# Relational graph layer followed by a top-2 mixture of 16 experts

A Trainium2 kernel in Tile, and a series of changes to it. Each change is traced through the code, then its result is given.

The kernel normalises 640 padded node rows, multiplies them by a self weight and by eight relation weights in each of two directions, and keeps the relation rows in the DRAM tables `h_tab`. Edges are sorted into 88 chunks of 128 per direction; for each chunk an indirect DMA from the GpSimd queue fills a `gin` tile `g`, VectorE builds a 0/1 tile `to` that serves up to four chunks, and TensorE accumulates their product into a PSUM tile `m`. The generators in `adding` are advanced chunk by chunk through `add`, interleaved with the routing steps in `tiles`, and the last chunk of a node tile calls `finish`, which adds the residual, normalises, and writes `hn_rows` and `out`. Routing picks two of 16 experts per token; quarter rows of `hn_rows` are gathered by slot, passed through the gate, up and down matmuls, and added to their destination rows by indirect DMAs. The framework derives the semaphores from tile accesses, and a tile keeps its pool slot until its last traced reader is done.

## The inputs

The reference program's inputs, by name, type and shape:

~~~text
x: float32 [625, 512]
src: int32 [10625]
dst: int32 [10625]
edge_type_8: int32 [10625]
L0_gnn_W_self: float32 [512, 512]
L0_gnn_b_self: float32 [512]
L0_gnn_W_rel: float32 [16, 512, 512]
L0_gnn_b_rel: float32 [16, 512]
L0_ffn_router_w: float32 [16, 512]
L0_ffn_gate_w: float32 [16, 512, 1024]
L0_ffn_up_w: float32 [16, 512, 1024]
L0_ffn_down_w: float32 [16, 1024, 512]
~~~

## The kernel

This version passes the check below. Parts that the changes do not touch are left out, as marked.

~~~python
from contextlib import ExitStack, nullcontext
from itertools import chain, islice
import concourse.bass as bass
import concourse.tile as tile
from concourse import mybir
from concourse.bass import ds, ts
from concourse._compat import with_exitstack
F32 = mybir.dt.float32
BF16 = mybir.dt.bfloat16
F16 = mybir.dt.float16
I32 = mybir.dt.int32
U32 = mybir.dt.uint32
AF = mybir.ActivationFunctionType
ALU = mybir.AluOpType
AX = mybir.AxisListType
ET = mybir.EngineType
P = 128
N = 625
NT = 5
NP = NT * P
E = 10625
EC = 84
EP = EC * P
D = 512
KD = D // P
R = 8
NX = 16
F = 1024
KF = F // P
EPS = 1e-5
STAGES = ((8,), (4, 7, 8))
CAPS = (((18, 18, 18, 18, 16),), ((8, 8, 8, 8, 7), (7, 7, 7, 7, 6), (3, 3, 3, 3, 3)))
NCH = 88
NOSLOT = 120 * P
AHEAD = 20
HP = P // 2
Q = 32
NQ = P // Q
HQ = F // NQ
NS, SU, SA = 2, 3, 2
RANKS = (4, 6, 3, 1)
ORDER = [13, 0, 10, 1, 11, 2, 12, 4, 5, 3, 6, 7, 8, 9]
C4, C3, C5, C2 = 0, 4 * RANKS[2], 4 * RANKS[2] + 3 * RANKS[1], 4 * RANKS[2] + 3 * RANKS[1] + 5
NU = C2 + 2 * RANKS[0]
NOV = (2 * N) // P + NX
SG = 6
CG = 4
AWAY = 4096.0
# ... lines 49 to 65 left out
):
    nc = tc.nc
    PSUM = bass.MemoryType.PSUM
    dram = ctx.enter_context(tc.tile_pool(name="dram", bufs=1, space=bass.MemoryType.DRAM))
    const = ctx.enter_context(tc.tile_pool(name="const", bufs=1))
    small = ctx.enter_context(tc.tile_pool(name="small", bufs=2))
    ract = ctx.enter_context(tc.tile_pool(name="ract", bufs=1))
    wts = [ctx.enter_context(tc.tile_pool(name="wts0", bufs=1))]
    right = ctx.enter_context(ExitStack())
    pg = ctx.enter_context(tc.tile_pool(name="pg", bufs=4, space=PSUM))
    pr = ctx.enter_context(tc.tile_pool(name="pr", bufs=2, space=PSUM))
    py = ctx.enter_context(tc.tile_pool(name="py", bufs=2, space=PSUM))
    gnn = ctx.enter_context(ExitStack())
    act = gnn.enter_context(tc.tile_pool(name="act", bufs=1))
    h_tab = [dram.tile([R * NP, D], F32, name=f"h_tab{d}") for d in range(2)]
    hn_rows = dram.tile([NP, D], F32, name="hn_rows")
    xs = act.tile([P, NT, D], F32, name="xs")
    for j in range(NT):
        nc.sync.dma_start(xs[:, j, :], x[ts(j, P), :])
    src_i = const.tile([P, EC], I32, name="src_i")
    dst_i = const.tile([P, EC], I32, name="dst_i")
    rel_i = const.tile([P, EC], I32, name="rel_i")
# ... lines 88 to 90 left out
    rw = const.tile([P, KD, NX], F32, name="rw")
    for k in range(KD):
        nc.scalar.dma_start(rw[ts(k, Q)], router_w[ts(k, P), :].rearrange("(q i) e -> i q e", i=Q))
    diff = const.tile([P, P], I32, name="diff")
    nc.gpsimd.iota(diff, pattern=[[1, P]], base=0, channel_multiplier=-1)
    ident = const.tile([P, P], F32, name="ident")
    nc.vector.tensor_scalar(ident, diff, 0.0, None, op0=ALU.is_equal)
    before = const.tile([P, P], BF16, name="before")
    nc.vector.tensor_scalar(before, diff, 0.0, None, op0=ALU.is_gt)
    ones = const.tile([P, P], BF16, name="ones")
    nc.vector.memset(ones, 1.0)
    count_i = const.tile([P, P], I32, name="count_i")
    nc.gpsimd.iota(count_i, pattern=[[1, P]], base=0, channel_multiplier=0)
    count_f = const.tile([P, P], F32, name="count_f")
    nc.vector.tensor_copy(count_f, count_i)
    count_h = const.tile([P, P], F16, name="count_h")
    nc.vector.tensor_copy(count_h, count_i)
    zeros = const.tile([P, D], F32, name="zeros")
    nc.vector.memset(zeros, 0.0)
    def parts(row):
        return row.rearrange("p (q k i) -> p k q i", q=NQ, i=Q)
    def layernorm(o, xs, tiles, of=None):
        n = len(tiles)
        mv = small.tile([P, n, 2], F32, name="mv")
        for i, j in enumerate(tiles):
            st = small.tile([P, 6], F32, name="st")
            nc.vector.bn_stats(st, xs[:, j, :])
            nc.vector.bn_aggr(mv[:, i, :], st)
        var = small.tile([P, n], F32, name="var")
        nc.vector.tensor_scalar(var, mv[:, :, 1], EPS, None, op0=ALU.add)
        root = small.tile([P, n], F32, name="root")
        nc.scalar.activation(root, var, AF.Sqrt)
        r0 = small.tile([P, n], F32, name="r0")
        nc.vector.reciprocal(r0, root)
        t0 = small.tile([P, n], F32, name="t0")
        nc.vector.tensor_tensor(t0, r0, r0, ALU.mult)
        nc.vector.tensor_tensor(t0, t0, var, ALU.mult)
        nc.vector.tensor_scalar(t0, t0, -0.5, 1.5, op0=ALU.mult, op1=ALU.add)
        r1 = small.tile([P, n], F32, name="r1")
        nc.vector.tensor_tensor(r1, r0, t0, ALU.mult)
        for i, j in enumerate(tiles):
            to, row = o[:, j, :], xs[:, j, :]
            if of:
                to, row = of(to), row.rearrange("p (k q i) -> p k q i", q=NQ, i=Q)
            nc.vector.tensor_scalar(
                to, row, mv[:, i, 0:1], r1[:, i : i + 1],
                op0=ALU.subtract, op1=ALU.mult,
            )
    valid = ract.tile([P, 1], F32, name="valid")
    nc.vector.tensor_scalar(valid, diff[:, 0:1], float(-(N - (NT - 1) * P)), None, op0=ALU.is_gt)
    count_v = ract.tile([P, NX], F32, name="count_v")
    nc.vector.tensor_scalar(count_v, count_f[:, :NX], 1.0, valid, op0=ALU.add, op1=ALU.mult)
    nc.vector.tensor_scalar(count_v, count_v, -1.0, None, op0=ALU.add)
    quarter_i = ract.tile([P, 1], I32, name="quarter_i")
    nc.vector.tensor_scalar(quarter_i, diff[:, 0:1], -1.0, None, op0=ALU.mult)
    nc.vector.tensor_scalar(quarter_i, quarter_i, 5, None, op0=ALU.logical_shift_right)
    quarter = ract.tile([P, 1], F32, name="quarter")
    nc.vector.tensor_scalar(quarter, quarter_i, float(-NQ), None, op0=ALU.add)
    half = ract.tile([P, 1], F32, name="half")
    nc.vector.tensor_scalar(half, diff[:, 0:1], float(-HP), None, op0=ALU.is_le)
    told = ract.tile([P, NT, 2, 5], BF16, name="told")
    token_i = ract.tile([P, NT], I32, name="token_i")
# ... lines 153 to 159 left out
    bits = ract.tile([P, NT], I32, name="bits")
# ... lines 161 to 164 left out
    step_f = ract.tile([P, SU + 1], F32, name="step_f")
    nc.vector.tensor_scalar(step_f, count_f[:, : SU + 1], float(Q), None, op0=ALU.mult)
    token_4 = ract.tile([P, NT], F32, name="token_4")
    nc.vector.tensor_scalar(token_4, token_i, float(NQ), None, op0=ALU.mult)
    tie = ract.tile([P, NX], F32, name="tie")
    nc.vector.tensor_scalar(tie, count_f[:, :NX], float(NS), 65536.0, op0=ALU.is_lt, op1=ALU.mult)
    nc.vector.tensor_tensor(tie, tie, count_f[:, :NX], ALU.add)
    slot_q = const.tile([P, NQ, Q], BF16, name="slot_q")
    nc.vector.tensor_copy(slot_q, count_f[:, None, :Q].to_broadcast([P, NQ, Q]))
    n_again = const.tile([1, 1], I32, name="n_again")
    early = []
    def load_expert(e, queue=None):
        pool = wts[0]
        wts.append(wts.pop(0))
        wgu = pool.tile([P, KD, 2, F], F32, name="wgu")
        wd = pool.tile([P, KF, D], F32, name="wd")
        for t, w in ((wgu[:, :, 0, :], gate_w), (wgu[:, :, 1, :], up_w), (wd, down_w)):
            s = w[e] if isinstance(e, int) else w[ds(e, 1)].rearrange("o k f -> (o k) f")
            behind = tc.issue_after(early.pop(0)) if early else nullcontext()
            with behind:
                (queue or nc.sync).dma_start(t, s.rearrange("(k p) f -> p k f", p=P))
        return wgu, wd
    agg = act.tile([P, NT * D], F32, name="agg")
    with gnn:
        sorting = right.enter_context(ExitStack())
        gw = sorting.enter_context(tc.tile_pool(name="gw", bufs=2, side="right"))
        gsort = sorting.enter_context(tc.tile_pool(name="gsort", bufs=2, side="right"))
        goh = gnn.enter_context(tc.tile_pool(name="goh", bufs=3))
        messages = gnn.enter_context(ExitStack())
        gact = messages.enter_context(tc.tile_pool(name="gact", bufs=1))
        gin = messages.enter_context(tc.tile_pool(name="gin", bufs=AHEAD))
        loads = []
        def load_w(w, b):
            wt = gw.tile([P, KD, D], F32, name="wt")
            load = nc.sync.dma_start(wt, w.rearrange("(k p) o -> p k o", p=P))
            loads.append(load.ins)
            bt = gw.tile([P, D], F32, name="bt")
            nc.sync.dma_start(bt, b[None, :].to_broadcast([P, D]))
            return wt, bt
        ws, bs = load_w(w_self, b_self)
        xn = agg.rearrange("p (j d) -> p j d", j=NT)
        layernorm(xn, xs, range(NT))
        xT = gw.tile([P, KD, NP], F32, name="xT", bufs=1)
        for j in range(NT):
            pT = pr.tile([P, KD, P], F32, name="pT")
# ... lines 210 to 212 left out
        def linear(wt, j):
            o = pg.tile([P, D], F32, name="o", tag="gu")
            for k in range(KD):
                nc.tensor.matmul(o, xT[:, k, ts(j, P)], wt[:, k, :], start=(k == 0), stop=(k == KD - 1))
            return o
        for j in range(NT):
            nc.vector.tensor_tensor(agg[:, ts(j, D)], linear(ws, j), bs, ALU.add)
        def relation(d, r):
            wt, bt = load_w(w_rel[d * R + r], b_rel[d * R + r])
            for j in range(NT):
                hs = goh.tile([P, D], F32, name="hs", bufs=3)
                nc.vector.tensor_tensor(hs, linear(wt, j), bt, ALU.add)
                nc.scalar.dma_start(h_tab[d][r * NP + j * P : r * NP + (j + 1) * P, :], hs)
                yield
        missed = gact.tile([P, 2], F32, name="missed")
        found = [
            (gact.tile([P, NCH], I32, name="rows", tag=f"rows{d}"), gact.tile([P, NCH], F32, name="node", tag=f"node{d}"))
            for d in range(2)
        ]
        def sort(d):
            key, other = (src_i, dst_i) if d == 0 else (dst_i, src_i)
            rows, node = found[d]
            row = gsort.tile([P, EC], I32, name="row")
            nc.vector.scalar_tensor_tensor(row, rel_i, float(NP), other, op0=ALU.mult, op1=ALU.add)
            def bits(i, what, by, name, dtype=F32):
                t = gsort.tile([P, EC], I32, name="bits")
                nc.vector.tensor_scalar(t, i, by, None, op0=what)
                o = gsort.tile([P, EC], dtype, name=name)
                nc.vector.tensor_copy(o, t)
                return o
# ... lines 243 to 245 left out
            vals = gsort.tile([P, EC, 2], F16, name="vals")
            hi = gsort.tile([P, EC], I32, name="bits")
# ... lines 248 to 252 left out
            real = gsort.tile([P, EC], F32, name="real")
            nc.vector.tensor_scalar(real, key, float(N), None, op0=ALU.is_lt)
            cell = gsort.tile([P, EC], F32, name="cell")
            nc.vector.scalar_tensor_tensor(cell, real, -8.0, bucket, op0=ALU.mult, op1=ALU.add)
            slot = gsort.tile([P, EC], F32, name="slot")
            yield
            base = 0
            for g, caps in enumerate(CAPS[d]):
                now = cell
                if len(CAPS[d]) > 1:
                    now = gsort.tile([P, EC], F32, name="now")
# ... lines 264 to 268 left out
                    if g > 0:
                        took = gsort.tile([P, EC], F32, name="took")
                        nc.vector.tensor_scalar(took, slot, 0.0, 8.0, op0=ALU.is_lt, op1=ALU.mult)
                        nc.vector.tensor_tensor(now, took, now if STAGES[d][g] < R else cell, ALU.add)
                hot = gsort.tile([P, NT, EC], F32, name="hot", bufs=1)
                upto = gsort.tile([P, NT, EC], F32, name="upto", bufs=1)
# ... lines 275 to 279 left out
                total = gsort.tile([P, NT], BF16, name="total")
                nc.vector.tensor_copy(total, upto[:, :, EC - 1])
                pc = pr.tile([P, NT], F32, name="pc", tag="pT")
                nc.tensor.matmul(pc, before, total, start=True, stop=True)
                off = gsort.tile([P, NT], F32, name="off")
# ... lines 285 to 296 left out
                into = slot if g == 0 else gsort.tile([P, EC], F32, name="into")
# ... lines 298 to 301 left out
            none = gsort.tile([P, EC], F32, name="none")
            nc.vector.scalar_tensor_tensor(none, slot, 0.0, real, op0=ALU.is_equal, op1=ALU.mult)
            nc.vector.tensor_reduce(missed[:, d : d + 1], none, AX.X, ALU.max)
            slot_i = gsort.tile([P, EC], I32, name="slot_i")
# ... lines 306 to 309 left out
            ps = py.tile([P, 2, NCH], F32, name="ps", tag="y")
            for g in range(EC // SG):
                cs = ts(g, SG)
                at = gsort.tile([P, SG, P], F16, name="at")
# ... lines 314 to 319 left out
                oc = gsort.tile([P, SG, NCH], F16, name="oc")
# ... lines 321 to 326 left out
                val = gsort.tile([P, SG, 2, NCH], F16, name="val")
# ... lines 328 to 337 left out
            got = gsort.tile([P, 2, NCH], F32, name="got")
            nc.scalar.copy(got, ps)
            low_i = gsort.tile([P, NCH], I32, name="low_i")
            nc.vector.tensor_copy(low_i, got[:, 1, :])
            part = gsort.tile([P, NCH], I32, name="part")
# ... lines 343 to 349 left out
        for d in range(2):
            c = 0
            for g, caps in enumerate(CAPS[d]):
                for j, cap in enumerate(caps):
                    plan.append((d, STAGES[d][g], c, cap, j))
                    c += cap
        def chunks(p):
            return [(p[0], p[2] + i) for i in range(p[3])]
        cell = {(p[0], p[1], p[4]): chunks(p) for p in plan}
        one, two = STAGES[1][:2]
        own_cells = [(j, cell[0, R, j]) for j in range(NT)] + [(j, cell[1, one, j]) for j in range(NT - 2)]
        own_cells.append((0, cell[1, two, 0]))
        early_of = [[], cell[1, two, 1], cell[1, two, 2]] + [cell[1, one, j] + cell[1, two, j] for j in (3, 4)]
        late = [cell[1, R, j] for j in range(NT)]
        relations_of = {(d, c): n for d, n, c0, cap, _ in plan for c in range(c0, c0 + cap)}
        e3, e4 = early_of[3:]
        order = [dc for _, cs in own_cells for dc in cs] + early_of[1] + early_of[2] + e3[:3]
        order += late[0] + e3[3:6] + late[1] + e3[6:11] + late[2] + e3[11:] + late[3] + e4 + late[4]
        order = [(d, relations_of[d, c], c) for d, c in order]
        assert len(set(order)) == 2 * NCH
        fetched = {}
        def gather(count):
            for _ in range(count):
                d, n, c = order.pop(0)
                g = gin.tile([P, D], F32, name="g")
                nc.gpsimd.indirect_dma_start(
                    out=g, out_offset=None, in_=h_tab[d][: n * NP, :],
                    in_offset=bass.IndirectOffsetOnAxis(ap=found[d][0][:, c : c + 1], axis=0),
                )
                fetched[d, c] = g
        def collect(cells, pool, tag, done, onto=False):
            for j, chunks in cells:
                m = pool.tile([P, D], F32, name="m", tag=tag)
                if onto:
                    nc.tensor.matmul(m, ident, agg[:, ts(j, D)], start=True, stop=False)
                places = []
                for i, (d, c) in enumerate(chunks):
                    while (d, c) not in fetched:
                        gather(1)
                    if not places:
                        n = 1
                        while n < CG and chunks[i + n : i + n + 1] == [(d, c + n)]:
                            n += 1
                        to = goh.tile([P, CG, P], F32, name="to")
                        nc.vector.tensor_tensor(
                            to[:, :n],
                            count_f[:, None, :].to_broadcast([P, n, P]),
                            found[d][1][:, c : c + n, None].to_broadcast([P, n, P]),
                            ALU.is_equal,
                        )
                        places = [to[:, k, :] for k in range(n)]
                    nc.tensor.matmul(
                        m, places.pop(0), fetched.pop((d, c)),
                        start=(i == 0 and not onto), stop=(i == len(chunks) - 1),
                    )
                    if i == len(chunks) - 1:
                        done(j, m)
                    yield
        def added(j, m):
            nc.vector.tensor_tensor(agg[:, ts(j, D)], agg[:, ts(j, D)], m, ALU.add)
        pieces = chain(sort(0), sort(1))
        next(pieces)
# ... lines 412 to 414 left out
        for _ in pieces:
            pass
        missed_b = gsort.tile([P, 2], BF16, name="missed_b")
        nc.vector.tensor_copy(missed_b, missed)
        pc = pr.tile([P, 2], F32, name="pc", tag="pT")
        nc.tensor.matmul(pc, ones, missed_b, start=True, stop=True)
        again = gsort.tile([1, 1], F32, name="again")
        nc.vector.tensor_reduce(again, pc[0:1, :], AX.X, ALU.max)
        nc.vector.tensor_scalar(n_again, again, 1.0, None, op0=ALU.min)
        cells = collect(own_cells, py, "y", added)
        def among(relations, n):
            tiles = chain.from_iterable(relation(1, r) for r in relations)
            n_tiles = len(relations) * NT
            for i, _ in enumerate(tiles):
                for _ in islice(cells, (i + 1) * n // n_tiles - i * n // n_tiles):
                    pass
# ... lines 431 to 439 left out
        wts.insert(0, right.enter_context(tc.tile_pool(name="wts1", bufs=1, side="right")))
        hn = agg.rearrange("p (j d) -> p j d", j=NT)
        lg = ract.tile([P, NT, NX], F32, name="lg")
        top = ract.tile([P, NT, 8], F32, name="top")
        idx = ract.tile([P, NT, 8], U32, name="idx")
        hot2 = ract.tile([P, NT, 2, NX], F32, name="hot2")
        mask = ract.tile([P, NT, NX], BF16, name="mask")
        mine0 = ract.tile([P, 2 * NT, SU, NS], BF16, name="mine0")
        tok0 = ract.tile([P, 2 * NT, SU, NS], F16, name="tok0")
        get0 = ract.tile([P, SU, NS], I32, name="get0")
        token0 = ract.tile([P, SU, NS], F32, name="token0")
        at = ract.tile([P, 2 * NT, P], BF16, name="at")
        place = py.tile([P, NT + 2, NX], F32, name="place", tag="y")
        pw0 = py.tile([P, SU, NS], F32, name="pw0", tag="y")
        def finish(j, m, xs=xs, hn=hn):
            nc.vector.scalar_tensor_tensor(xs[:, j, :], m, 0.0, xs[:, j, :], op0=ALU.max, op1=ALU.add)
            layernorm(hn, xs, [j], parts)
            nc.scalar.dma_start(hn_rows[ts(j, P), :], hn[:, j, :])
            nc.scalar.dma_start(out[ts(j, P), :], xs[:, j, :])
        def across(j, hn, goh):
            pT = pr.tile([P, KD, P], F32, name="pT")
            for k in range(KD):
                nc.tensor.transpose(pT[:, k, :], hn[:, j, ts(k, P)], ident)
            hT = goh.tile([P, KD, P], F32, name="hT", bufs=2)
            nc.scalar.copy(hT, pT)
            return hT
        def route(j, hT):
            pl = pr.tile([P, NX], F32, name="pl", tag="pT")
            for k in range(KD):
                nc.tensor.matmul(pl, hT[:, k, :], rw[:, k, :], start=(k == 0), stop=(k == KD - 1))
            nc.vector.tensor_copy(lg[:, j, :], pl)
            nc.vector.max(top[:, j, :], lg[:, j, :])
            nc.vector.max_index(idx[:, j, :], top[:, j, :], lg[:, j, :])
            nc.vector.tensor_tensor(
                hot2[:, j],
                (count_f if j < NT - 1 else count_v)[:, None, :NX].to_broadcast([P, 2, NX]),
                idx[:, j, :2, None].to_broadcast([P, 2, NX]),
                ALU.is_equal,
            )
            nc.vector.tensor_tensor(mask[:, j], hot2[:, j, 0], hot2[:, j, 1], ALU.add)
        def placed(j, place):
            for i in range(j):
                nc.tensor.matmul(place[:, j, :], ones, mask[:, i, :], start=(i == 0), stop=False)
            nc.tensor.matmul(place[:, j, :], before, mask[:, j, :], start=(j == 0), stop=True)
        def place_of(j, place):
            own = small.tile([P, 2, NX], F32, name="own")
            nc.vector.tensor_tensor(
                own, hot2[:, j], place[:, j, None, :].to_broadcast([P, 2, NX]), ALU.mult
            )
            own_f = small.tile([P, 2], F32, name="own_f")
            nc.vector.tensor_reduce(own_f, own, AX.X, ALU.add)
            own_i = small.tile([P, 2], I32, name="own_i")
            nc.vector.tensor_copy(own_i, own_f)
            nc.vector.tensor_scalar(own_i, own_i, Q - 1, None, op0=ALU.bitwise_and)
            in_unit = small.tile([P, 2], F32, name="in_unit")
            nc.vector.tensor_copy(in_unit, own_i)
            nc.vector.tensor_tensor(
                at[:, 2 * j : 2 * j + 2, :],
                slot_q.rearrange("p q t -> p (q t)")[:, None, :].to_broadcast([P, 2, P]),
                in_unit[:, :, None].to_broadcast([P, 2, P]),
                ALU.is_equal,
            )
            return own_f
        def fixed(j, own_f):
            past = small.tile([P, 2, SU + 1], F32, name="past")
            nc.vector.tensor_tensor(
                past,
                own_f[:, :, None].to_broadcast([P, 2, SU + 1]),
                step_f[:, None, :].to_broadcast([P, 2, SU + 1]),
                ALU.is_ge,
            )
            nc.vector.tensor_tensor(past[:, :, :SU], past[:, :, :SU], past[:, :, 1:], ALU.subtract)
            pairs = slice(2 * j, 2 * j + 2)
            nc.vector.tensor_tensor(
                mine0[:, pairs],
                past[:, :, :SU, None].to_broadcast([P, 2, SU, NS]),
                hot2[:, j, :, None, :NS].to_broadcast([P, 2, SU, NS]),
                ALU.mult,
            )
            nc.vector.tensor_scalar(tok0[:, pairs], mine0[:, pairs], token_4[:, j : j + 1], None, op0=ALU.mult)
        def told_first(units, pairs, all):
            for c in range(*pairs):
                nc.tensor.matmul(
                    pw0[:, units, :], at[:, c, :], tok0[:, c, units, :], start=(c == 0), stop=(c == all - 1)
                )
        def get_first(units, tiles):
            nc.vector.tensor_scalar(get0[:, units], pw0[:, units], quarter, 0.0, op0=ALU.add, op1=ALU.max)
            for s in range(NS):
                for g in range(SU)[units]:
                    nc.gpsimd.indirect_dma_start(
                        out=xb0[:, g, s, :], out_offset=None, in_=hn_quarters[: tiles * P * NQ],
                        in_offset=bass.IndirectOffsetOnAxis(ap=get0[:, g, s : s + 1], axis=0),
                    )
        def shift_first(place):
            nc.vector.tensor_tensor(
                place[:, NT - 1 : NT + 1, :NS], place[:, NT - 1 : NT + 1, :NS],
                unused[:, None, :].to_broadcast([P, 2, NS]), ALU.subtract,
            )
        def pairs_of_all(place):
            for i in range(NT):
                nc.tensor.matmul(place[:, NT, :], ones, mask[:, i, :], start=(i == 0), stop=(i == NT - 1))
        def turned(xb, xbT=None):
            if xbT is None:
                xbT = work.tile([P, KD, Q], F32, name="xbT", bufs=4)
            nc.vector.transpose(xbT, xb.rearrange("p (k t) -> p k t", t=Q))
            return xbT
        def gate_up(wgu, xbT):
            o = pg.tile([P, D], F32, name="o", tag="gu")
            for k in range(KD):
                last = gate_up_of(k, o, wgu, xbT)
            return o, last
        def gate_up_of(k, o, wgu, xbT):
            for c in range(NQ):
                last = nc.tensor.matmul(
                    o[ts(c, Q), :].rearrange("p (s m i) -> p s m i", s=2, i=Q),
                    xbT[:, k, :],
                    wgu[:, k].rearrange("p s (m c i) -> p s m c i", c=NQ, i=Q)[:, :, :, c, :],
                    start=(k == 0), stop=(k == KD - 1),
                )
            return last.ins
        def gated(o, weight, hidT, g):
            sil = work.tile([P, HQ], F32, name="sil")
            nc.scalar.activation(sil, o[:, :HQ], AF.Silu)
            hid = work.tile([P, HQ], F32, name="hid")
            if weight is None:
                nc.vector.tensor_tensor(hid, sil, o[:, HQ:], ALU.mult)
            else:
                nc.vector.scalar_tensor_tensor(hid, sil, weight, o[:, HQ:], op0=ALU.mult, op1=ALU.mult)
            return nc.vector.transpose(hidT[:, :, ts(g, Q)], hid.rearrange("p (m t) -> p m t", t=Q)).ins
        def hidden(n):
            t = work.tile([P, KF, P], F32, name="hidT", bufs=3)
            return t if n == NQ else t.rearrange("p k t -> p (k t)")[:, : KF * n * Q].rearrange("p (k t) -> p k t", k=KF)
        def down(wd, hidT, n, add, weight=None):
            y = py.tile([P, D], F32, name="y")
            ys = work.tile([P, D], F32, name="ys")
# ... lines 575 to 590 left out
            nc.gpsimd.indirect_dma_start(
                out=to, in_=ys[:rows, :width], in_offset=None,
                out_offset=bass.IndirectOffsetOnAxis(ap=add[:rows], axis=0),
                bounds_check=NP * D // width - 1, oob_is_err=False, compute_op=ALU.add,
            )
        hn_quarters = hn_rows.rearrange("n (q d) -> (n q) d", q=NQ)
        xb0 = ract.tile([P, SU, NS, P], F32, name="xb0")
        unused = ract.tile([P, NS], F32, name="unused")
        adding = [collect([(j, early_of[j] + late[j])], pg, "gu", finish, onto=True) for j in range(NT)]
        def add(j, n):
            for _ in islice(adding[j], n):
                pass
        def rest(j):
            hT = across(j, hn, goh)
            yield
            route(j, hT)
            yield
            placed(j, place)
            yield
            fixed(j, place_of(j, place))
            if j < NT - 1:
                told_first(slice(0, SA), (2 * j, 2 * j + 2), 2 * NT - 2)
            else:
                told_first(slice(SA, SU), (2 * j, 2 * j + 2), 2 * NT)
            yield
        tiles = [rest(j) for j in range(NT)]
        add(1, 7)
        add(2, 7)
        add(0, 3)
        add(3, 3)
        weights = [weights0, load_expert(1, nc.scalar)]
        add(3, 3)
        for j, of in enumerate(((3, 3), (3, 3), (4, 4))):
            next(tiles[j])
            add(j + 1, 3)
            next(tiles[j])
            add(of[0], 3)
            next(tiles[j])
            add(of[1], (2, 1, 1)[j])
            next(tiles[j])
        for n in (2, 2, 1):
            next(tiles[3])
            add(4, n)
        next(tiles[3])
        get_first(slice(0, SA), NT - 1)
        told_first(slice(SA, SU), (0, 2 * NT - 2), 2 * NT)
        def begun(e, g, xbT=None):
            o = pg.tile([P, D], F32, name="o", tag="gu")
            return o, weights[e][0], turned(xb0[:, g, e, :], xbT)
        xbT0 = ract.tile([P, 2, KD, Q], F32, name="xbT0")
        add(4, 6)
        o00, o01 = (begun(0, g, xbT0[:, g]) for g in range(2))
        add(4, 1)
        messages.close()
        work = right.enter_context(tc.tile_pool(name="work", bufs=2, side="right"))
        mact = right.enter_context(tc.tile_pool(name="mact", bufs=1, side="right"))
        for i in range(NT - 1):
            nc.tensor.matmul(place[:, NT + 1, :NS], ones, mask[:, i, :NS], start=(i == 0), stop=(i == NT - 2))
        nc.vector.tensor_scalar(
            unused, place[:, NT + 1, :NS], float(SA * Q), float(SA * Q), op0=ALU.min, op1=ALU.subtract
        )
        hidT0 = [hidden(SU) for _ in range(NS)]
        def steps(ks, o):
            for k in ks:
                last = gate_up_of(k, *o)
            return last
        steps(range(KD), o00)
        next(tiles[4])
    with ExitStack() as moe:
        wts.insert(0, moe.enter_context(tc.tile_pool(name="wts2", bufs=1)))
        steps((0, 1), o01)
        gated(o00[0], None, hidT0[0], 0)
        next(tiles[4])
        steps((2, 3), o01)
        o10, o11 = begun(1, 0), begun(1, 1)
        next(tiles[4])
        pairs_of_all(place)
        shift_first(place)
        steps((0, 1), o10)
        next(tiles[4])
        get_first(slice(SA, SU), NT)
        steps((2, 3), o10)
        steps(range(KD), o11)
        gated(o01[0], None, hidT0[0], 1)
        def fetch(get):
            xb = work.tile([P, P], F32, name="xb", bufs=10)
            nc.gpsimd.indirect_dma_start(
                out=xb, out_offset=None, in_=hn_quarters,
                in_offset=bass.IndirectOffsetOnAxis(ap=get, axis=0),
            )
            return xb
        def rows_to_add(token, name):
            n = token.shape[1]
            row = mact.tile([P, n], F32, name=f"row{name}")
            nc.vector.tensor_scalar(row, token, 0.0, AWAY, op0=ALU.is_equal, op1=ALU.mult)
            nc.vector.tensor_tensor(row, row, token, ALU.add)
            nc.vector.tensor_scalar(row, row, -1.0, None, op0=ALU.add)
            return row
        def by_slot(add, row, step, n):
            for g in range(n):
                nc.vector.tensor_copy(
                    add[ts(g, Q), :], row[ts(g, Q), :].rearrange("p (i s) -> p i s", s=step)[:, :, g]
                )
        def summed(who, name):
            n = who.shape[1]
            weight = mact.tile([P, n], F32, name=f"weight{name}")
            nc.vector.tensor_tensor(weight, who[:, :, 0], who[:, :, 1], ALU.add)
            nc.vector.tensor_tensor(weight, weight, who[:, :, 2], ALU.add)
            return weight
        def softmax():
            low = mact.tile([P, NT], F32, name="low")
            nc.vector.tensor_tensor(low, top[:, :, 1], top[:, :, 0], ALU.subtract)
            ex = mact.tile([P, NT], F32, name="ex")
            nc.scalar.activation(ex, low, AF.Exp)
            den = mact.tile([P, NT], F32, name="den")
            nc.vector.tensor_scalar(den, ex, 1.0, None, op0=ALU.add)
            wt2 = mact.tile([P, NT, 2], F32, name="wt2")
# ... lines 708 to 714 left out
        def row(name):
            return mact.tile([P, NX], F32, name=name)
        key = row("key")
        nc.vector.scalar_tensor_tensor(key, place[:, NT, :], float(NX), tie, op0=ALU.mult, op1=ALU.add)
        less = mact.tile([P, NX, NX], F32, name="less")
# ... lines 720 to 727 left out
        turn = mact.tile([1, NX, NX], F32, name="turn")
# ... lines 729 to 737 left out
        whose_f = mact.tile([1, NX], F32, name="whose_f")
        nc.vector.tensor_reduce(whose_f, turn, AX.X, ALU.add)
        whose = mact.tile([1, NX], I32, name="whose")
# ... lines 741 to 746 left out
        past = 512.0
        for first, units, a, b in (
            (r3, 1, 1.0, C3 - 3 * r3 - C2),
            (r4, 1, 1.0, C4 - 4 * r4 - C3 + 3 * r3),
            (r5, 1, 0.0, C5 - C4 - 4 * (r5 - r4)),
            (NX - NS, SU - 5, 0.0, past),
        ):
            nc.vector.tensor_scalar(t, rank, float(first), None, op0=ALU.is_ge)
            nc.vector.scalar_tensor_tensor(cap, t, float(units * Q), cap, op0=ALU.mult, op1=ALU.add)
            if a:
                nc.vector.scalar_tensor_tensor(t, rank, float(b), t, op0=ALU.add, op1=ALU.mult)
                nc.vector.tensor_tensor(start, start, t, ALU.add)
            else:
                nc.vector.scalar_tensor_tensor(start, t, float(b), start, op0=ALU.mult, op1=ALU.add)
        nc.vector.tensor_scalar(start, start, float(Q), None, op0=ALU.mult)
        def each(v):
            return v[:, None, :].to_broadcast([P, NT, NX])
        def units_of(place, cap, start):
            over, t = row("over"), row("t")
            over_i = mact.tile([P, NX], I32, name="over_i")
            nc.vector.tensor_tensor(t, place[:, NT, :], cap, ALU.subtract)
            nc.vector.tensor_scalar(over_i, t, 0.0, float(P - 1), op0=ALU.max, op1=ALU.add)
            nc.vector.tensor_scalar(over_i, over_i, 7, None, op0=ALU.logical_shift_right)
            ends, jump = row("ends"), row("jump")
            nc.vector.tensor_copy(over, over_i)
            nc.vector.tensor_tensor_scan(ends, over, zeros[:, :NX], 0.0, op0=ALU.add, op1=ALU.add)
            nc.vector.tensor_tensor(jump, ends, over, ALU.subtract)
            nc.vector.tensor_scalar(jump, jump, float(P), float(NU * Q), op0=ALU.mult, op1=ALU.add)
            nc.vector.tensor_tensor(jump, jump, cap, ALU.subtract)
            nc.vector.tensor_tensor(jump, jump, start, ALU.subtract)
            slot = mact.tile([P, NT, NX], F32, name="slot")
            nc.vector.tensor_tensor(slot, place[:, :NT, :], each(cap), ALU.is_ge)
            nc.vector.tensor_tensor(slot, slot, each(jump), ALU.mult)
            nc.vector.tensor_tensor(slot, slot, each(start), ALU.add)
            nc.vector.tensor_tensor(slot, slot, place[:, :NT, :], ALU.add)
            pick = mact.tile([P, NT, 2, NX], F32, name="pick")
            for i in range(2):
                nc.vector.tensor_tensor(pick[:, :, i], hot2[:, :, i], slot, ALU.mult)
            slot_f = mact.tile([P, 2 * NT], F32, name="slot_f")
            nc.vector.tensor_reduce(slot_f, pick.rearrange("p j i e -> p (j i) e"), AX.X, ALU.add)
            slot_i = mact.tile([P, 2 * NT], I32, name="slot_i")
            nc.vector.tensor_copy(slot_i, slot_f)
            nc.vector.tensor_scalar(slot_i, slot_i, 5, None, op0=ALU.logical_shift_right)
            side = mact.tile([P, 2 * NT], F32, name="side")
            nc.vector.tensor_copy(side, slot_i)
            return side, ends
        gated(o11[0], None, hidT0[1], 1)
        o02, o12 = begun(0, 2), begun(1, 2)
        steps(range(KD), o02)
        last = steps(range(KD), o12)
        side, ends = units_of(place, cap, start)
        def of_units(unit, n, name):
            mine = mact.tile([P, 2 * NT, n], BF16, name=f"mine{name}")
            nc.vector.tensor_tensor(
                mine,
                count_f[:, None, :n].to_broadcast([P, 2 * NT, n]),
                unit[:, :, None].to_broadcast([P, 2 * NT, n]),
                ALU.is_equal,
            )
            return mine
        def table(mine, what, pw, name):
            n, m = mine.shape[2], what.shape[3]
            val = mact.tile([P, 2 * NT, n, m], BF16, name=f"val{name}")
            nc.vector.tensor_tensor(
                val,
                mine[:, :, :, None].to_broadcast([P, 2 * NT, n, m]),
                what.rearrange("p j i q -> p (j i) q")[:, :, None, :].to_broadcast([P, 2 * NT, n, m]),
                ALU.mult,
            )
            for c in range(2 * NT):
                mm = nc.tensor.matmul(pw, at[:, c, :], val[:, c], start=(c == 0), stop=(c == 2 * NT - 1))
            return mm.ins
        def rows_to_get(who, name):
            n = who.shape[1]
            token = mact.tile([P, n], F32, name=f"token{name}")
            nc.vector.scalar_tensor_tensor(
                token, who[:, :, 0], 8.0, who[:, :, 1], op0=ALU.mult, op1=ALU.add
            )
            piece = mact.tile([P, n], F32, name=f"piece{name}")
            nc.vector.tensor_scalar(piece, token, float(NQ), quarter, op0=ALU.mult, op1=ALU.add)
            get = mact.tile([P, n], I32, name=f"get{name}")
            nc.vector.tensor_scalar(get, piece, 0.0, None, op0=ALU.max)
            return token, get
        mine = of_units(side, NU, "")
        pw = py.tile([P, NU, 2], F32, name="pw", tag="y")
        with tc.issue_after(last):
            table(mine, told[:, :, :, :2], pw, "_t")
        who = mact.tile([P, NU, 2], F32, name="who")
# ... lines 835 to 839 left out
        pv0 = pr.tile([P, SU * NS, 3], F32, name="pv0", tag="pT")
        table(mine0.rearrange("p c g s -> p c (g s)"), told[:, :, :, 2:], pv0, "_0")
        who0 = mact.tile([P, SU * NS, 3], F32, name="who0")
# ... lines 843 to 846 left out
        add0 = mact.tile([P, NS], I32, name="add0")
        by0 = mact.tile([P, NS], F32, name="by0")
# ... lines 849 to 851 left out
        pw_w = pr.tile([P, NU, 3], F32, name="pw_w", tag="pT")
        table(mine, told[:, :, :, 2:], pw_w, "_w")
        who_w = mact.tile([P, NU, 3], F32, name="who_w")
# ... lines 855 to 861 left out
        for n, c, e in ((4, C4, C3), (3, C3, C5 + 3), (2, C5 + 3, NU)):
            adds[n] = mact.tile([P, (e - c) // n], I32, name=f"adds{n}")
# ... lines 864 to 882 left out
        def fetch_next():
            if columns:
                u = columns.pop(0)
                rows.append(fetch(get_i[:, u : u + 1]))
# ... lines 887 to 890 left out
        for r, c, n in blocks:
# ... lines 892 to 899 left out
            for g in range(n):
# ... lines 901 to 904 left out
                fetch_next()
            if waiting is not None:
                down(*waiting)
            i = (c - first[n]) // n
            waiting = (wd, hidT, n, adds[n][:, i : i + 1])
        down(*waiting)
        n_more = mact.tile([1, 1], I32, name="n_more")
        owner_i = mact.tile([1, NOV], I32, name="owner_i")
        unit = mact.tile([P, 2 * NT], F32, name="unit")
        def blocks_past(side, ends):
            nc.vector.tensor_copy(n_more, ends[0:1, NX - 1 : NX])
            later = mact.tile([1, NOV, NX], F32, name="later")
# ... lines 917 to 922 left out
            owner = mact.tile([1, NOV], F32, name="owner")
# ... lines 924 to 926 left out
        def all_again():
            room = wts[0].tile([P, KD, 2, F], F32, name="wgu").rearrange("p k s f -> p (k s f)")
# ... lines 929 to 931 left out
            ws = wts[0].tile([P, KF, D], F32, name="wd")
# ... lines 933 to 938 left out
            for j in range(NT):
                pT = pr.tile([P, KD, P], F32, name="pT")
# ... lines 941 to 943 left out
            for j in range(NT):
                o = pg.tile([P, D], F32, name="o", tag="gu")
# ... lines 946 to 948 left out
            with tc.For_i(0, EC, 1) as c:
                for d, key, other in ((0, src_i, dst_i), (1, dst_i, src_i)):
                    message = work.tile([P, 1], I32, name="message")
# ... lines 952 to 954 left out
                    node = work.tile([P, 1], F32, name="node")
                    nc.vector.tensor_copy(node, key[:, ds(c, 1)])
                    g = work.tile([P, D], F32, name="ys")
# ... lines 958 to 961 left out
                    for j in range(NT):
                        to = work.tile([P, P], F32, name="xb", bufs=10)
                        nc.vector.tensor_scalar(to, count_f, float(j * P), node, op0=ALU.add, op1=ALU.is_equal)
                        m = py.tile([P, D], F32, name="m", tag="y")
                        nc.tensor.matmul(m, to, g, start=True, stop=True)
                        nc.vector.tensor_tensor(hn[:, j, :], hn[:, j, :], m, ALU.add)
            place = py.tile([P, NT + 1, NX], F32, name="place", tag="y")
# ... lines 969 to 978 left out
        with tc.issue_after(last_hid):
            blocks_past(side, ends)
            n_rest = mact.tile([1, 1], I32, name="n_rest")
            nc.vector.tensor_tensor(n_rest, n_more, n_again, ALU.add)
            nc.vector.tensor_scalar(n_rest, n_rest, 1.0, None, op0=ALU.min)
        def loops(n, most, why):
            v = nc.values_load(n, min_val=0, max_val=most, skip_runtime_bounds_check_because=why)
            return tc.For_i(0, v, 1)
        with loops(n_rest, 1, "0 or 1"):
            with loops(n_again, 1, "0 or 1"):
                all_again()
            with loops(n_more, NOV, "the blocks past each expert's slots, of 2 * 625 pairs") as b:
# ... lines 991 to 995 left out
                pw = py.tile([P, NQ, 5], F32, name="pw", tag="y")
                table(of_units(unit, NQ, "_b"), told, pw, "_b")
                nc.vector.tensor_scalar(unit, unit, float(-NQ), None, op0=ALU.add)
                who = mact.tile([P, NQ, 5], F32, name="who_b")
# ... lines 1000 to 1002 left out
                add = mact.tile([P, 1], I32, name="add_b")
# ... lines 1004 to 1009 left out
def kernel(x, src, dst, edge_type_8, L0_gnn_W_self, L0_gnn_b_self, L0_gnn_W_rel, L0_gnn_b_rel,
# ... lines 1011 to 1014 left out
    def edges(a, fill):
        a = np.asarray(a)
        return np.concatenate([a, np.full(EP - E, fill, a.dtype)]).reshape(P, EC)
# ... lines 1018 to 1034 left out
    args = [
        nc.dram_tensor(k, v.shape, mybir.dt.from_np(v.dtype), kind="ExternalInput").ap()
        for k, v in arrays.items()
    ]
    args.append(nc.dram_tensor("out_0", (NP, D), F32, kind="ExternalOutput").ap())
# ... lines 1040 to 1044 left out
~~~

## The check

Each version is built for the chip and then run in the instruction-level simulator with its race detector on. The run must end, and the outputs must be finite and agree with the reference within bounds. A version can fail by a data race (a PSUM bank conflict among them), a semaphore race, a deadlock, NaN or inf, wrong values, a read of memory that it has not written, or a refusal by the build. The simulator fills memory that was never written with NaN and refuses most reads of bytes that still belong to an earlier tile. Tile gives a tile its slot at its first write; tiles of one tag take their slots in the order in which the code first writes them, while other ready work may be reordered; a deadlock over slots is found when the kernel is built.

## Change 1, to the kernel above

This one passes the check and is taken as given; some later changes start from it.

~~~diff
--- before.py
+++ after.py
@@ -8,6 +8,7 @@
 F32 = mybir.dt.float32
 BF16 = mybir.dt.bfloat16
 F16 = mybir.dt.float16
+F32R = mybir.dt.float32r
 I32 = mybir.dt.int32
 U32 = mybir.dt.uint32
 AF = mybir.ActivationFunctionType
@@ -32,7 +33,7 @@
 CAPS = (((18, 18, 18, 18, 16),), ((8, 8, 8, 8, 7), (7, 7, 7, 7, 6), (3, 3, 3, 3, 3)))
 NCH = 88
 NOSLOT = 120 * P
-AHEAD = 20
+AHEAD = 14
 HP = P // 2
 Q = 32
 NQ = P // Q
@@ -173,7 +174,7 @@
     nc.vector.tensor_copy(slot_q, count_f[:, None, :Q].to_broadcast([P, NQ, Q]))
     n_again = const.tile([1, 1], I32, name="n_again")
     early = []
-    def load_expert(e, queue=None):
+    def load_expert(e):
         pool = wts[0]
         wts.append(wts.pop(0))
         wgu = pool.tile([P, KD, 2, F], F32, name="wgu")
@@ -182,7 +183,7 @@
             s = w[e] if isinstance(e, int) else w[ds(e, 1)].rearrange("o k f -> (o k) f")
             behind = tc.issue_after(early.pop(0)) if early else nullcontext()
             with behind:
-                (queue or nc.sync).dma_start(t, s.rearrange("(k p) f -> p k f", p=P))
+                nc.sync.dma_start(t, s.rearrange("(k p) f -> p k f", p=P))
         return wgu, wd
     agg = act.tile([P, NT * D], F32, name="agg")
     with gnn:
@@ -390,7 +391,7 @@
                         n = 1
                         while n < CG and chunks[i + n : i + n + 1] == [(d, c + n)]:
                             n += 1
-                        to = goh.tile([P, CG, P], F32, name="to")
+                        to = goh.tile([P, CG, P], F32R, name="to")
                         nc.vector.tensor_tensor(
                             to[:, :n],
                             count_f[:, None, :].to_broadcast([P, n, P]),
@@ -398,10 +399,13 @@
                             ALU.is_equal,
                         )
                         places = [to[:, k, :] for k in range(n)]
-                    nc.tensor.matmul(
-                        m, places.pop(0), fetched.pop((d, c)),
-                        start=(i == 0 and not onto), stop=(i == len(chunks) - 1),
-                    )
+                    g, at = fetched.pop((d, c)), places.pop(0)
+                    hi = goh.tile([P, D], F32R, name="hi")
+                    nc.scalar.copy(hi, g)
+                    lo = goh.tile([P, D], F32R, name="lo")
+                    nc.vector.tensor_tensor(lo, g, hi, ALU.subtract)
+                    nc.tensor.matmul(m, at, hi, start=(i == 0 and not onto), stop=(i == len(chunks) - 1))
+                    pass
                     if i == len(chunks) - 1:
                         done(j, m)
                     yield
@@ -455,7 +459,7 @@
             nc.vector.scalar_tensor_tensor(xs[:, j, :], m, 0.0, xs[:, j, :], op0=ALU.max, op1=ALU.add)
             layernorm(hn, xs, [j], parts)
             nc.scalar.dma_start(hn_rows[ts(j, P), :], hn[:, j, :])
-            nc.scalar.dma_start(out[ts(j, P), :], xs[:, j, :])
+            nc.sync.dma_start(out[ts(j, P), :], xs[:, j, :])
         def across(j, hn, goh):
             pT = pr.tile([P, KD, P], F32, name="pT")
             for k in range(KD):
@@ -618,7 +622,7 @@
         add(2, 7)
         add(0, 3)
         add(3, 3)
-        weights = [weights0, load_expert(1, nc.scalar)]
+        weights = [weights0, load_expert(1)]
         add(3, 3)
         for j, of in enumerate(((3, 3), (3, 3), (4, 4))):
             next(tiles[j])
@@ -761,7 +765,7 @@
         nc.vector.tensor_scalar(start, start, float(Q), None, op0=ALU.mult)
         def each(v):
             return v[:, None, :].to_broadcast([P, NT, NX])
-        def units_of(place, cap, start):
+        def units_of(place, cap, start, between=None):
             over, t = row("over"), row("t")
             over_i = mact.tile([P, NX], I32, name="over_i")
             nc.vector.tensor_tensor(t, place[:, NT, :], cap, ALU.subtract)
@@ -778,7 +782,10 @@
             nc.vector.tensor_tensor(slot, place[:, :NT, :], each(cap), ALU.is_ge)
             nc.vector.tensor_tensor(slot, slot, each(jump), ALU.mult)
             nc.vector.tensor_tensor(slot, slot, each(start), ALU.add)
-            nc.vector.tensor_tensor(slot, slot, place[:, :NT, :], ALU.add)
+            added = nc.vector.tensor_tensor(slot, slot, place[:, :NT, :], ALU.add)
+            if between is not None:
+                with tc.issue_after(added.ins):
+                    between()
             pick = mact.tile([P, NT, 2, NX], F32, name="pick")
             for i in range(2):
                 nc.vector.tensor_tensor(pick[:, :, i], hot2[:, :, i], slot, ALU.mult)
@@ -791,10 +798,14 @@
             nc.vector.tensor_copy(side, slot_i)
             return side, ends
         gated(o11[0], None, hidT0[1], 1)
-        o02, o12 = begun(0, 2), begun(1, 2)
+        o02 = begun(0, 2)
         steps(range(KD), o02)
-        last = steps(range(KD), o12)
-        side, ends = units_of(place, cap, start)
+        o12 = []
+        def last_unit():
+            o12.append(begun(1, 2))
+            o12.append(steps(range(KD), o12[0]))
+        side, ends = units_of(place, cap, start, last_unit)
+        o12, last = o12
         def of_units(unit, n, name):
             mine = mact.tile([P, 2 * NT, n], BF16, name=f"mine{name}")
             nc.vector.tensor_tensor(
~~~

## Change 2, on top of change 1

~~~diff
--- before.py
+++ after.py
@@ -391,7 +391,7 @@
                         n = 1
                         while n < CG and chunks[i + n : i + n + 1] == [(d, c + n)]:
                             n += 1
-                        to = goh.tile([P, CG, P], F32R, name="to")
+                        to = goh.tile([P, CG, P], F32, name="to")
                         nc.vector.tensor_tensor(
                             to[:, :n],
                             count_f[:, None, :].to_broadcast([P, n, P]),
@@ -399,13 +399,10 @@
                             ALU.is_equal,
                         )
                         places = [to[:, k, :] for k in range(n)]
-                    g, at = fetched.pop((d, c)), places.pop(0)
-                    hi = goh.tile([P, D], F32R, name="hi")
-                    nc.scalar.copy(hi, g)
-                    lo = goh.tile([P, D], F32R, name="lo")
-                    nc.vector.tensor_tensor(lo, g, hi, ALU.subtract)
-                    nc.tensor.matmul(m, at, hi, start=(i == 0 and not onto), stop=(i == len(chunks) - 1))
-                    pass
+                    nc.tensor.matmul(
+                        m, places.pop(0), fetched.pop((d, c)),
+                        start=(i == 0 and not onto), stop=(i == len(chunks) - 1),
+                    )
                     if i == len(chunks) - 1:
                         done(j, m)
                     yield
~~~

The change returns the message sums to float32, multiplying the gathered tile `g` directly by `to` and dropping `hi` and `lo`, while `AHEAD` stays at 14. Two things are to be checked: whether 14 `gin` slots suffice when each `g` is held until its matmul rather than its copies, and whether every matmul accumulating into `m` has operands of matching type and correct start and stop flags.

`order` lists the 119 chunks of `own_cells` as `collect` takes them, so `while (d, c) not in fetched` gathers each just before its matmul. Later it runs ahead once: `e3[:3]` stands before `late[0]`, so `add(0, 3)` gathers three chunks of tile 3 first, and the next `add(3, 3)` takes them. The printed calls thus need 4 of 14 slots. The `to` tiles have 3 slots, and at most two are unfinished: the part-used group of `adding[3]` and the current one. Every matmul that frees a `g` can therefore run. Dropping `hi` and `lo` only shrinks `goh`.

`to` and `g` are both F32, as are `ident` and `agg`. With `onto`, the `ident` matmul carries `start=True` and the first chunk does not; without it, `i == 0` starts. Only the last chunk stops. Each `m` is 512 F32 values, one 2 KiB bank. The Trainium skill's page "PSUM — Partial Sum Buffer" states that a starting matmul clears bits in its own bank only, so no other group disturbs the sum.

Verdict: it passes the check.

Result: the version passed the check.

## Change 3, on top of change 1

~~~diff
--- before.py
+++ after.py
@@ -782,10 +782,7 @@
             nc.vector.tensor_tensor(slot, place[:, :NT, :], each(cap), ALU.is_ge)
             nc.vector.tensor_tensor(slot, slot, each(jump), ALU.mult)
             nc.vector.tensor_tensor(slot, slot, each(start), ALU.add)
-            added = nc.vector.tensor_tensor(slot, slot, place[:, :NT, :], ALU.add)
-            if between is not None:
-                with tc.issue_after(added.ins):
-                    between()
+            nc.vector.tensor_tensor(slot, slot, place[:, :NT, :], ALU.add)
             pick = mact.tile([P, NT, 2, NX], F32, name="pick")
             for i in range(2):
                 nc.vector.tensor_tensor(pick[:, :, i], hot2[:, :, i], slot, ALU.mult)
@@ -798,14 +795,10 @@
             nc.vector.tensor_copy(side, slot_i)
             return side, ends
         gated(o11[0], None, hidT0[1], 1)
-        o02 = begun(0, 2)
+        o02, o12 = begun(0, 2), begun(1, 2)
         steps(range(KD), o02)
-        o12 = []
-        def last_unit():
-            o12.append(begun(1, 2))
-            o12.append(steps(range(KD), o12[0]))
-        side, ends = units_of(place, cap, start, last_unit)
-        o12, last = o12
+        last = steps(range(KD), o12)
+        side, ends = units_of(place, cap, start)
         def of_units(unit, n, name):
             mine = mact.tile([P, 2 * NT, n], BF16, name=f"mine{name}")
             nc.vector.tensor_tensor(
~~~

The change traces `begun(1, 2)` and its matmuls before `units_of` again, instead of inside it behind the instruction `added`. Two things are to be checked: whether the `gu` slot of `pg` and the `xbT` slot that `o12` takes are released by work that does not wait on `o12`, and whether `last` still names a matmul that can precede those of `table` without a cycle.

`pg` has 4 `gu` slots, and the first-round units take them as `o00`, `o01`, `o10`, `o11`, `o02`, `o12`. The readers of `o00` and `o01` are the activation and the multiply inside `gated(o00[0], None, hidT0[0], 0)` and `gated(o01[0], None, hidT0[0], 1)`, both traced earlier and fed by `weights[0]` and `xbT0` alone. With those two slots back, the other four units fit together. `o00` and `o01` use `xbT0` from `ract`, so `begun(1, 0)`, `begun(1, 1)`, `begun(0, 2)` and `begun(1, 2)` are the first four users of the tag with `bufs=4`, and the `xbT` of `o12` waits for no release.

`last` is still what `steps(range(KD), o12)` returns, the final matmul instruction. Its operands are `weights[1][0]` and the transpose of `xb0[:, 2, 1, :]`, filled by `get_first(slice(SA, SU), NT)`. `units_of`, `mine` and `table` are traced later and feed neither. `tc.issue_after(last)` puts the ten matmuls of `table` behind it, a forward edge only. The dropped edge merely held the VectorE transpose behind `added`; its data dependence on `xb0` remains.

Verdict: it passes the check.

Result: the version passed the check.

## Change 4, to the kernel above

~~~diff
--- before.py
+++ after.py
@@ -363,8 +363,8 @@
         late = [cell[1, R, j] for j in range(NT)]
         relations_of = {(d, c): n for d, n, c0, cap, _ in plan for c in range(c0, c0 + cap)}
         e3, e4 = early_of[3:]
-        order = [dc for _, cs in own_cells for dc in cs] + early_of[1] + early_of[2] + e3[:3]
-        order += late[0] + e3[3:6] + late[1] + e3[6:11] + late[2] + e3[11:] + late[3] + e4 + late[4]
+        order = [dc for _, cs in own_cells for dc in cs] + early_of[1] + early_of[2] + e3[:2]
+        order += late[0] + e3[2:5] + late[1] + e3[5:10] + late[2] + e3[10:] + late[3] + e4 + late[4]
         order = [(d, relations_of[d, c], c) for d, c in order]
         assert len(set(order)) == 2 * NCH
         fetched = {}
@@ -377,29 +377,26 @@
                     in_offset=bass.IndirectOffsetOnAxis(ap=found[d][0][:, c : c + 1], axis=0),
                 )
                 fetched[d, c] = g
+        places = {}
         def collect(cells, pool, tag, done, onto=False):
             for j, chunks in cells:
                 m = pool.tile([P, D], F32, name="m", tag=tag)
                 if onto:
                     nc.tensor.matmul(m, ident, agg[:, ts(j, D)], start=True, stop=False)
-                places = []
                 for i, (d, c) in enumerate(chunks):
                     while (d, c) not in fetched:
                         gather(1)
-                    if not places:
-                        n = 1
-                        while n < CG and chunks[i + n : i + n + 1] == [(d, c + n)]:
-                            n += 1
+                    if (d, c // CG) not in places:
                         to = goh.tile([P, CG, P], F32, name="to")
                         nc.vector.tensor_tensor(
-                            to[:, :n],
-                            count_f[:, None, :].to_broadcast([P, n, P]),
-                            found[d][1][:, c : c + n, None].to_broadcast([P, n, P]),
+                            to,
+                            count_f[:, None, :].to_broadcast([P, CG, P]),
+                            found[d][1][:, c // CG * CG : c // CG * CG + CG, None].to_broadcast([P, CG, P]),
                             ALU.is_equal,
                         )
-                        places = [to[:, k, :] for k in range(n)]
+                        places[d, c // CG] = to
                     nc.tensor.matmul(
-                        m, places.pop(0), fetched.pop((d, c)),
+                        m, places[d, c // CG][:, c % CG, :], fetched.pop((d, c)),
                         start=(i == 0 and not onto), stop=(i == len(chunks) - 1),
                     )
                     if i == len(chunks) - 1:
@@ -517,17 +514,19 @@
                 ALU.mult,
             )
             nc.vector.tensor_scalar(tok0[:, pairs], mine0[:, pairs], token_4[:, j : j + 1], None, op0=ALU.mult)
-        def told_first(units, pairs, all):
-            for c in range(*pairs):
+        def told_first(j):
+            a = SA if j == NT - 1 else 0
+            for c in (2 * j, 2 * j + 1):
                 nc.tensor.matmul(
-                    pw0[:, units, :], at[:, c, :], tok0[:, c, units, :], start=(c == 0), stop=(c == all - 1)
+                    pw0[:, a:, :], at[:, c, :], tok0[:, c, a:, :],
+                    start=(c == 0), stop=(c >= 2 * NT - 3),
                 )
-        def get_first(units, tiles):
+        def get_first(units):
             nc.vector.tensor_scalar(get0[:, units], pw0[:, units], quarter, 0.0, op0=ALU.add, op1=ALU.max)
             for s in range(NS):
                 for g in range(SU)[units]:
                     nc.gpsimd.indirect_dma_start(
-                        out=xb0[:, g, s, :], out_offset=None, in_=hn_quarters[: tiles * P * NQ],
+                        out=xb0[:, g, s, :], out_offset=None, in_=hn_quarters,
                         in_offset=bass.IndirectOffsetOnAxis(ap=get0[:, g, s : s + 1], axis=0),
                     )
         def shift_first(place):
@@ -608,16 +607,13 @@
             placed(j, place)
             yield
             fixed(j, place_of(j, place))
-            if j < NT - 1:
-                told_first(slice(0, SA), (2 * j, 2 * j + 2), 2 * NT - 2)
-            else:
-                told_first(slice(SA, SU), (2 * j, 2 * j + 2), 2 * NT)
+            told_first(j)
             yield
         tiles = [rest(j) for j in range(NT)]
         add(1, 7)
         add(2, 7)
         add(0, 3)
-        add(3, 3)
+        add(3, 2)
         weights = [weights0, load_expert(1, nc.scalar)]
         add(3, 3)
         for j, of in enumerate(((3, 3), (3, 3), (4, 4))):
@@ -632,8 +628,7 @@
             next(tiles[3])
             add(4, n)
         next(tiles[3])
-        get_first(slice(0, SA), NT - 1)
-        told_first(slice(SA, SU), (0, 2 * NT - 2), 2 * NT)
+        get_first(slice(0, SA))
         def begun(e, g, xbT=None):
             o = pg.tile([P, D], F32, name="o", tag="gu")
             return o, weights[e][0], turned(xb0[:, g, e, :], xbT)
@@ -668,7 +663,7 @@
         shift_first(place)
         steps((0, 1), o10)
         next(tiles[4])
-        get_first(slice(SA, SU), NT)
+        get_first(slice(SA, SU))
         steps((2, 3), o10)
         steps(range(KD), o11)
         gated(o01[0], None, hidT0[0], 1)
~~~

The change shares `to` tiles across cells through one `places` dictionary, shifts the gather order, takes one `adding[3]` step fewer, merges the `told_first` passes and gathers from all of `hn_quarters`. Two things are to be checked: whether each `to` has its last reader before its `goh` slot is needed again, and whether `adding[3]` still reaches its last chunk, so that `finish` runs for tile 3.

`places` is keyed by `(d, c // CG)`, so a `to` stays live until every chunk of its aligned four is multiplied, and the tag has 3 slots in `goh`. In direction 1, chunk 39 of `own_cells` writes group 36–39, whose chunks 36 to 38 belong to tile 4. `add(0, 3)` writes group 72–75, whose chunk 72 also belongs to tile 4. `add(2, 3)` writes group 80–83, whose chunks 82 and 83 are in `late[3]`.

The next `to` is group 64–67, for chunk 64 in `adding[3]`. Chunks 82 and 83 accumulate into that same `m` after 64, so group 80–83 stays. The first chunks of tile 4's `m` are 32 to 35, whose `to` is first written after group 64–67, so 36 to 38 and 72 wait too. All three holders wait for the tile that waits for them. Twenty gathered chunks behind it (64–66, 82, 83, 32–38, 67–72, 85, 86) fill `gin`, and chunk 87 finds no slot.

`adding[3]` also gets 17 steps for 18 chunks, so `finish(3, m)` never runs. That would show only in a run; slots are settled at the build.

Verdict: it deadlocks.

Result: the version deadlocked.

~~~text
DeadlockException: Deadlock detected!
Tile to_2620 (needed by I-2621, InstTensorTensor from kernel.py::391) is waiting for a slot of tag 'to' (without tag= or offset=, a tile's tag is its name) of pool 'goh' (bufs=3); all of that tag's slots are held by to_2228, to_2392, to_2568.
Tile g_2842 (needed by I-2845, InstDMACopy from kernel.py::375) is waiting for a slot of tag 'g' (without tag= or offset=, a tile's tag is its name) of pool 'gin' (bufs=20); all of that tag's slots are held by g_2616, g_2625, g_2654, g_2659, g_2664, g_2685, g_2692, g_2697, g_2705, g_2734, g_2739, g_2754, g_2759, g_2768, g_2806, g_2811, g_2816, g_2821, g_2826, g_2833.
If the tiles on a line above must be live at the same time, raise bufs= for their tag or give some of them another tag.
  line 1035, in kernel: with tile.TileContext(nc) as tc:
~~~

## Change 5, to the kernel above

~~~diff
--- before.py
+++ after.py
@@ -527,7 +527,7 @@
             for s in range(NS):
                 for g in range(SU)[units]:
                     nc.gpsimd.indirect_dma_start(
-                        out=xb0[:, g, s, :], out_offset=None, in_=hn_quarters[: tiles * P * NQ],
+                        out=xb0[:, g, s, :], out_offset=None, in_=hn_quarters,
                         in_offset=bass.IndirectOffsetOnAxis(ap=get0[:, g, s : s + 1], axis=0),
                     )
         def shift_first(place):
~~~

The change makes both `get_first` calls gather from the whole of `hn_quarters` rather than from the rows of the first `tiles` tiles. Two things are to be checked: whether the first call's indices in `get0` name only rows of `hn_rows` already written, and whether the ordering between those gathers and the `hn_rows` write by `finish` for the last tile forms no cycle.

`get0[:, :2]` is computed from `pw0`, into which `told_first(slice(0, SA), (2 * j, 2 * j + 2), 2 * NT - 2)` has summed columns 0 to 7, the pairs of tiles 0 to 3. Empty slots are clamped to row 0 by `op1=ALU.max`. The kernel above uses these same indices in `hn_quarters[: tiles * P * NQ]`, 4 × 128 × 4 = 2048 rows from the same base, so the same bytes move. By then `adding[0]` to `adding[3]` have taken 3, 10, 10 and 18 steps, all their chunks, so `finish` has traced the writes of those rows and the gathers wait for them. The second call already had 5 × 128 × 4 = 2560 rows, the whole table.

At the first call `adding[4]` has taken 3 + 1 + 2 + 2 + 1 = 9 of 16 steps; `finish` for tile 4 follows in the later `add(4, 1)`. The new overlap therefore makes its `hn_rows` write wait for 2 × 2 gathers. Those need `get0` and tiles 0 to 3, write into the single tile `xb0`, and use nothing of tile 4's `m`. No path leads back, so no cycle arises.

Verdict: it passes the check.

Result: the version passed the check.
